# A change to a kernel

A Trainium2 kernel in Tile. Each change is traced through the code before it is run; then its result is given, and at the end why.

## The inputs

From the reference program:

~~~python
kernel_name = 'mk_conv_preact_d2_conv_nchw32_f4a4f8'
def setup_inputs(seed: int = 0):
    np.random.seed(seed)
    _w = jnp.asarray
    def _rec_inputs():
        import jax
        import jax.numpy as jnp
        _gk = jax.random.key(seed)
        x = 0.007807 + 0.1251 * jax.random.normal(jax.random.fold_in(_gk, 1), (32, 32, 128, 128), jnp.float32)
        return x
    x = _rec_inputs()
    def _L0_conv_setup():
        import jax, jax.numpy as jnp
        import numpy as np
        NUM_ITER = 5
        B_S, C, N_C = (32, 32, 128)
        key = jax.random.key(seed)
        X = jax.random.normal(key, (B_S, C, N_C, N_C), dtype=jnp.float32)
        A = jnp.einsum('bcij,bckj->bcik', X, X) / N_C
        A = A + 0.001 * jnp.eye(N_C, dtype=jnp.float32)
        return {'A': A}
    _L0_conv_all = _L0_conv_setup()
    _L0_conv_in = {k: v for k, v in _L0_conv_all.items() if k in ()}
    del _L0_conv_all
    def _L1_conv_setup():
        import jax, jax.numpy as jnp
        import numpy as np
        M1 = 32
        M2 = 32
        key = jax.random.key(seed)
        k1, k2, k3 = jax.random.split(key, 3)
        in_ch, out_ch = (32, 32)
        scale = 1.0 / (in_ch * out_ch)
        x = jax.random.normal(k1, (8, in_ch, 256, 256), dtype=jnp.float32)
        weights1 = scale * jax.random.uniform(k2, (in_ch, out_ch, M1, M2), dtype=jnp.float32)
        weights2 = scale * jax.random.uniform(k3, (in_ch, out_ch, M1, M2), dtype=jnp.float32)
        return {'x': x, 'weights1': weights1, 'weights2': weights2}
    _L1_conv_all = _L1_conv_setup()
    _L1_conv_in = {k: v for k, v in _L1_conv_all.items() if k in ('weights1', 'weights2', )}
    del _L1_conv_all
    return {
        "x": x,
        "L1_conv_weights1": _L1_conv_in["weights1"],
        "L1_conv_weights2": _L1_conv_in["weights2"],
    }
~~~

## The kernel

This version passes the check below.

~~~python
from contextlib import ExitStack
import concourse.bass as bass
import concourse.tile as tile
from concourse import mybir
from concourse.masks import make_identity
from concourse._compat import with_exitstack
F32 = mybir.dt.float32
AF = mybir.ActivationFunctionType
ALU = mybir.AluOpType
AX = mybir.AxisListType
PSUM = bass.MemoryType.PSUM
DRAM = bass.MemoryType.DRAM
P = 128
B = 32
C = 32
G = 16
LANES, LESS = 7, 4
FAR, NEAR = 20 / 7, 13 / 4
GROUPS = (21, 8, 3)
QA = 3 + 12 ** (1 / 3)
QR = 2 * QA - 9
QD = 39 / QA
EYE = 36 / 16
QS = EYE / QD
MS = -QA * QS
FIRST = GROUPS[0] - 1
NB = 8
EPS = 1e-5
K = 64
KK = 16
L = 32
T_FW = slice(0, 64)
T_FH = slice(64, 192)
T_IH = slice(192, 320)
T_IW = slice(320, 576)
T_COLS = 576
@with_exitstack
def conv_preact_kernel(
    ctx: ExitStack,
    tc: tile.TileContext,
    x: bass.AP,
    xt_in: bass.AP,
    wk: bass.AP,
    table: bass.AP,
    out: bass.AP,
):
    nc = tc.nc
    const = ctx.enter_context(tc.tile_pool(name="const", bufs=1))
    dram = ctx.enter_context(tc.tile_pool(name="dram", bufs=1, space=DRAM))
    tab = const.tile([P, T_COLS], F32, name="tab")
    nc.sync.dma_start(out=tab, in_=table)
    ident = const.tile([P, P], F32, name="ident")
    make_identity(nc, ident)
    eye1 = const.tile([P, 1, P], F32, name="eye")
    nc.vector.tensor_scalar_mul(eye1[:, 0, :], ident, EYE)
    eye = eye1.to_broadcast([P, 4, P])
    avg_mean = const.tile([P, P], F32, name="avg_mean")
    nc.vector.memset(avg_mean, -1.0 / 512)
    avg_v = const.tile([P, 1], F32, name="avg_v")
    nc.vector.memset(avg_v, 0.5 / (P * P))
    avg_0 = const.tile([P, 1], F32, name="avg_0")
    nc.vector.memset(avg_0, -P * P / 256)
    mid = [dram.tile([P, C, P], F32, name=f"mid{b}", tag=f"mid{b}") for b in range(B)]
    xs, od = [], []
    for i, n in enumerate(GROUPS):
        few = n <= NB
        shape = [KK // 2, P, n, 64] if few else [KK, P, B, 32]
        xs.append(dram.tile(shape, F32, name=f"xs{i}", tag=f"xs{i}"))
        shape = [KK, 4, 32, 8 * C] if few else [KK, 4, B, L * C]
        od.append(dram.tile(shape, F32, name=f"od{i}", tag=f"od{i}"))
    where = [(i, b) for i, n in enumerate(GROUPS) for b in range(n)]
    stp = ctx.enter_context(tc.tile_pool(name="stp", bufs=3))
    up = ctx.enter_context(tc.tile_pool(name="up", bufs=1))
    sp = ctx.enter_context(tc.tile_pool(name="sp", bufs=1))
    small = ctx.enter_context(tc.tile_pool(name="small", bufs=1))
    phase = ctx.enter_context(ExitStack())
    sets = phase.enter_context(tc.tile_pool(name="sets", bufs=1))
    ps8 = ctx.enter_context(tc.tile_pool(name="ps8", bufs=8, space=PSUM))
    first = ExitStack()
    early = first.enter_context(tc.tile_pool(name="early", bufs=1, side="right"))
    modes = inv = None
    diags, plain = [], []
    def change():
        nonlocal modes, inv, early
        first.close()
        early = None
        modes = ctx.enter_context(tc.tile_pool(name="modes", bufs=1, side="right"))
        inv = ctx.enter_context(tc.tile_pool(name="inv", bufs=1, side="right"))
        for i in range(2):
            diags.append(modes.tile([P, 2048], F32, name=f"diag{i}"))
            plain.append(modes.tile([P, 1024], F32, name=f"plain{i}"))
    tail = False
    def page(name):
        return modes.tile([P, 1024], F32, tag="page", name=name, bufs=3)
    def bank():
        return ps8.tile([P, 4, P], F32, tag="ps", name="ps")
    def root(v, n, tag, f=1.0):
        s0 = small.tile([P, n], F32, tag=f"{tag}_s0", name=f"{tag}_s0")
        nc.scalar.activation(s0, v, AF.Sqrt, scale=1.0 / (f * f))
        q = small.tile([P, n], F32, tag=f"{tag}_q", name=f"{tag}_q")
        nc.vector.reciprocal(q, s0)
        nc.vector.tensor_mul(q, q, v)
        nc.vector.scalar_tensor_tensor(q, q, 1.0 / (f * f), s0, ALU.mult, ALU.add)
        s = small.tile([P, n], F32, tag=f"{tag}_s", name=f"{tag}_s", bufs=2)
        nc.vector.tensor_scalar_mul(s, q, 0.5 * f)
        return s
    def moments(st, tag):
        per = st.shape[1] // G
        f = st.rearrange("p (g c) (e t) -> p g (c e) t", c=per, t=3)
        ms = small.tile([P, G], F32, tag=f"{tag}_ms", name=f"{tag}_ms")
        nc.vector.tensor_reduce(ms, f[:, :, :, 1], AX.X, ALU.add)
        yield
        pm = bank()[:, 0, 0:G]
        nc.tensor.matmul(pm, avg_mean, ms, start=True, stop=True)
        nm = small.tile([P, G], F32, tag=f"{tag}_nm", name=f"{tag}_nm", bufs=2)
        nc.vector.tensor_scalar_mul(nm, pm, 2 / per)
        d = small.tile([P, G, 2 * per], F32, tag=f"{tag}_d", name=f"{tag}_d")
        nc.vector.tensor_tensor(
            d, f[:, :, :, 1], nm[:, :, None].to_broadcast([P, G, 2 * per]), ALU.add
        )
        nc.vector.tensor_mul(d, d, d)
        nc.vector.scalar_tensor_tensor(d, d, 128.0 / per, f[:, :, :, 2], ALU.mult, ALU.add)
        return ms, nm, d
    kept = tc.keep_in_program_order
    def prep(b, made):
        st = small.tile([P, C, 6], F32, tag="a_st", name=f"a_st{b}", bufs=2)
        tiles = []
        def load(i):
            t = stp.tile([P, 4, P], F32, tag="xs", name=f"xs{b}_{i}")
            kept(nc.scalar.dma_start(out=t, in_=xt_in[b, :, 4 * i : 4 * i + 4, :]))
            tiles.append(t)
        for i in range(3):
            load(i)
        yield
        for i in range(C // 4):
            for c in range(4):
                nc.vector.bn_stats(st[:, 4 * i + c, :], tiles[i][:, c, :])
            yield
            if i + 3 < C // 4:
                load(i + 3)
        _, nm, d = yield from moments(st, "a")
        q = small.tile([P, C], F32, tag="a_qs", name=f"a_qs{b}")
        nc.vector.tensor_reduce(
            q, d.rearrange("p g (c e) -> p (g c) e", e=2), AX.X, ALU.add
        )
        yield
        pq = bank()[:, 0, 0:C]
        nc.tensor.matmul(pq, avg_mean, q, start=True, stop=True)
        v = small.tile([P, C + G], F32, tag="a_v", name=f"a_v{b}")
        nc.vector.tensor_scalar_mul(v[:, 0:C], pq, -512 / (P * P))
        yield
        vg = small.tile([P, G], F32, tag="a_vg", name=f"a_vg{b}")
        nc.vector.tensor_reduce(
            vg, v[:, 0:C].rearrange("p (g c) -> p g c", c=2), AX.X, ALU.add
        )
        nc.vector.tensor_scalar(v[:, C:], vg, 0.5, EPS, ALU.mult, ALU.add)
        s = root(v, C + G, "a_r")
        iv = small.tile([P, C + G], F32, tag="a_inv", name=f"a_inv{b}")
        nc.vector.reciprocal(iv, s)
        yield
        sc = small.tile([P, C], F32, tag="a_sc", name=f"a_sc{b}", bufs=2)
        nc.vector.tensor_scalar_mul(sc, iv[:, 0:C], MS / P)
        n = small.tile([P, G, 2], F32, tag="a_n", name=f"a_n{b}")
        nc.vector.tensor_tensor(
            n,
            s[:, 0:C].rearrange("p (g c) -> p g c", c=2),
            iv[:, C:, None].to_broadcast([P, G, 2]),
            ALU.mult,
        )
        nn = small.tile([P, C], F32, tag="a_nn", name=f"a_nn{b}")
        nc.vector.tensor_scalar_mul(
            nn, n.rearrange("p g c -> p (g c)"), P * (1.5 / EYE) ** 2
        )
        sn = root(nn, C, "a_t")
        scr = small.tile([P, C], F32, tag="a_scr", name=f"a_scr{b}", bufs=2)
        nc.vector.tensor_scalar_mul(scr, sc, QR * QS / MS)
        off = small.tile([P, G, 2], F32, tag="a_off", name=f"a_off{b}", bufs=2)
        nc.vector.tensor_tensor(
            off,
            scr.rearrange("p (g c) -> p g c", c=2),
            nm[:, :, None].to_broadcast([P, G, 2]),
            ALU.mult,
        )
        off = off.rearrange("p g c -> p (g c)")
        offm = small.tile([P, C], F32, tag="a_offm", name=f"a_offm{b}", bufs=2)
        nc.vector.tensor_scalar_mul(offm, off, MS / (QR * QS))
        made[b] = (nm, sc, offm, sn, scr, off)
        yield
    rooms = dict(b=(6, 2), xt=(10, 5), x=(4, 3), r=(4, 3), v=(3, 3), w=(3, 3), q=(3, 3), y=(4, 3))
    rooms.update(m=(3, 3), mb=(2, 1), t=(3, 2), y4=(2, 2), turn=(0, 3))
    turns = dict.fromkeys(rooms, 0)
    def four(tag, far):
        n, more = rooms[tag]
        if far:
            turns[tag] += 1
            if turns[tag] % (n + more) >= n:
                return early.tile([P, 4, P], F32, tag=tag + "_early", name=tag, bufs=more)
        return sets.tile([P, 4, P], F32, tag=tag, name=tag, bufs=n)
    def taken(ps, tag, far, f=1.0):
        t = four(tag, far)
        if f == 1.0:
            nc.scalar.copy(t, ps)
        else:
            nc.scalar.mul(t, ps, f)
        return t
    def plus(ps, f, t, tag, far):
        s = four(tag, far)
        nc.vector.scalar_tensor_tensor(s, ps, f, t, ALU.mult, ALU.add)
        return s
    def blocks(t):
        return t.rearrange("p c x -> p (c x)").rearrange("p (a c j) -> p a c j", a=4, c=4)
    def plus_eye(mb, far):
        r = four("r", far)
        if far:
            nc.gpsimd.tensor_tensor(
                blocks(r).rearrange("p a c j -> p c a j"),
                mb.rearrange("p c (a j) -> p c a j", a=4),
                eye.rearrange("p c (a j) -> p c a j", a=4),
                ALU.add,
            )
        else:
            nc.gpsimd.tensor_tensor(r, mb, eye, ALU.add)
        return r
    def products(lhsT, rhs):
        ps = bank()
        for j in range(4):
            nc.tensor.matmul(ps[:, j, :], lhsT[:, j], rhs[:, j], start=True, stop=True)
        return ps
    def transposed(t):
        ps = bank()
        for j in range(4):
            nc.tensor.transpose(ps[:, j, :], t[:, j, :], ident)
        return ps
    def is_far(b):
        return 0 < b < FIRST
    raw = {}
    def fetch(b, g):
        xt, t = four("xt", is_far(b)), four("b", is_far(b))
        kept(nc.scalar.dma_start(out=t, in_=x[b, :, 4 * g : 4 * g + 4, :]))
        kept(nc.scalar.dma_start(out=xt, in_=xt_in[b, :, 4 * g : 4 * g + 4, :]))
        raw[b, g] = xt, t
    norms = []
    def staged(b, g, nm, sc, offm, sn, scr, off):
        m = four("x", is_far(b))
        xt, mb = raw.pop((b, g))
        def on_scalar(t, x, offset, scale, c):
            c = slice(c, c + 1)
            kept(
                nc.scalar.activation(t, x, AF.Identity, bias=offset[:, c], scale=scale[:, c])
            )
        for j in range(4):
            c = 4 * g + j
            if j < 2 or not is_far(b):
                kept(
                    nc.gpsimd.tensor_scalar(
                        m[:, j, :],
                        xt[:, j, :],
                        nm[:, c // 2 : c // 2 + 1],
                        sc[:, c : c + 1],
                        ALU.add,
                        ALU.mult,
                    )
                )
            else:
                on_scalar(m[:, j, :], xt[:, j, :], offm, sc, c)
            on_scalar(mb[:, j, :], mb[:, j, :], off, scr, c)
            yield
        ready.append((xt, m, mb, plus_eye(mb, is_far(b))))
        yield
    def quartic(m, mb, r, far):
        v = plus(products(mb, m), -1 / (QA * QR * QS), m, "v", far)
        if far:
            t = four("turn", far)
            nc.vector.transpose(blocks(t), v.rearrange("p c (b i) -> p b c i", b=4))
            held = dram.tile([P, 512], F32, name="turn", tag="turn", bufs=8)
            kept(nc.sync.dma_start(out=held, in_=t.rearrange("p c x -> p (c x)")))
            yield
            w = four("w", far)
            wb = blocks(w).rearrange("p a c j -> p a (c j)")
            for b in range(4):
                rows = slice(32 * b, 32 * b + 32)
                src = held[:, P * b : P * b + P].rearrange("(a i) x -> i a x", a=4)
                kept(nc.sync.dma_start(out=wb[rows], in_=src))
            yield
            yield
            nc.gpsimd.tensor_tensor(w, w, r, ALU.add)
            w = blocks(w).rearrange("p a c j -> p c a j")
        else:
            yield
            w = plus(transposed(v), 1.0, r, "w", far)
        yield
        q = plus(products(v, w), 1 / (16 * QS * QS), eye, "q", far)
        yield
        if far:
            yield
        return q
    def newton(g, sn, xt, m, mb, r, far):
        q = yield from quartic(m, mb, r, far)
        y = taken(products(q, m), "y", far, 1 / MS)
        yield
        m = taken(products(q, y), "m", far, MS)
        yield
        mb = taken(transposed(m), "mb", far, QR * QS / MS)
        r = plus_eye(mb, far)
        yield
        q = yield from quartic(m, mb, r, far)
        pw, py = products(q, m), products(q, y)
        w, y = taken(pw, "t", far, 1 / MS), four("y4", far)
        for j in range(4):
            c = 4 * g + j
            nc.scalar.mul(y[:, j, :], py[:, j, :], sn[:, c : c + 1])
        yield
        t = plus(products(w, q), -0.5 * EYE / 1.5, eye, "t", far)
        yield
        if far:
            yield
        nc.vector.tensor_tensor(xt, products(t, y), xt, ALU.add)
        yield
    folds = {}
    settled = []
    def settle(b, g, st, xt):
        kept(nc.sync.dma_start(out=mid[b][:, 4 * g : 4 * g + 4, :], in_=xt))
        if g % 2 == 0:
            folds[b, g // 2] = sets.tile([P, 8, P], F32, tag="fold", name=f"fold{b}_{g}", bufs=3)
        f = folds[b, g // 2][:, 4 * (g % 2) : 4 * (g % 2) + 4, :]
        for half, op in enumerate((ALU.add, ALU.subtract)):
            nc.gpsimd.tensor_tensor(
                f[:, :, 64 * half : 64 * half + 64], xt[:, :, 0:64], xt[:, :, 64:128], op
            )
        for j in range(2):
            nc.vector.bn_stats(
                st[:, 2 * g + j, :], xt[:, 2 * j : 2 * j + 2, :].rearrange("p c h -> p (c h)")
            )
        settled.append((b, g))
        yield
    def forward(b, q, u):
        fs = [folds.pop((b, 2 * q + i)) for i in range(2)]
        ps = bank()
        out = ps.rearrange("p j x -> p (j x)").rearrange("p (c h) -> p c h", h=64)
        cos, sin = (slice(T_FW.start + 32 * i, T_FW.start + 32 * i + 32) for i in range(2))
        for i in (1, 0):
            rows = slice(64 * i + 32, 64 * i + 64)
            kept(
                nc.tensor.matmul(
                    out[rows, :, 1:64], tab[:, sin], fs[i][:, :, 65:128], start=True, stop=True
                )
            )
            rows = slice(64 * i, 64 * i + 32)
            kept(
                nc.tensor.matmul(out[rows], tab[:, cos], fs[i][:, :, 0:64], start=True, stop=True)
            )
        for i in (1, 0):
            rows = slice(64 * i + 32, 64 * i + 64)
            kept(
                nc.tensor.matmul(
                    out[rows, :, 0], tab[:, cos], fs[i][:, :, 64], start=True, stop=True
                )
            )
        sw = sp.tile([P, 4, P], F32, tag="sp", name="sw", bufs=2)
        nc.scalar.copy(sw, ps)
        yield
        ps = transposed(sw)
        for i in range(2):
            c = 8 * q + 4 * i
            nc.scalar.copy(
                u[:, :, :, c : c + 4].rearrange("h s l c -> h (s l) c"),
                ps[:, :, 64 * i : 64 * i + 64].rearrange("h c m -> h m c"),
            )
        yield
    def spectrum(b, u, st):
        uv = u.rearrange("h s (t e l) c -> h s e t (l c)", e=2, l=4)
        ps = [bank() for _ in range(2)]
        for s in range(2):
            for i in range(2):
                for e in range(2):
                    rows = slice(64 * i, 64 * i + 64)
                    nc.tensor.matmul(
                        ps[i][64 * e : 64 * e + 64, 0:2, :],
                        tab[rows, T_FH.start + s * K : T_FH.start + (s + 1) * K],
                        uv[rows, s, e],
                        start=(s == 0),
                        stop=(s == 1),
                    )
        z = sp.tile([P, 4, P], F32, tag="sp", name="z", bufs=2)
        for i in range(2):
            nc.scalar.copy(
                z.rearrange("p t (l i c) -> p (t l) i c", i=2, c=G)[:, :, i, :],
                ps[i].rearrange("p a x -> p (a x)")[:, 0:256].rearrange("p (m c) -> p m c", c=G),
            )
        yield
        ms, _, d = yield from moments(st, "b")
        yield
        q = small.tile([P, G], F32, tag="b_qs", name=f"b_qs{b}")
        nc.vector.tensor_reduce(q, d, AX.X, ALU.add)
        qr = small.tile([P, 8, G], F32, tag="b_qr", name=f"b_qr{b}")
        nc.vector.tensor_copy(qr, q[:, None, :].to_broadcast([P, 8, G]))
        mr = small.tile([P, 2, G], F32, tag="b_mr", name=f"b_mr{b}")
        nc.vector.tensor_copy(mr, ms[:, None, :].to_broadcast([P, 2, G]))
        yield
        pv = bank()[:, 0, :]
        nc.tensor.matmul(
            pv[:, 0:1], qr.rearrange("p l g -> p (l g)"), avg_v, start=True, stop=True
        )
        nc.tensor.matmul(
            pv[0:C, 1:2], mr.rearrange("p c g -> p (c g)"), avg_0, start=True, stop=True
        )
        v = small.tile([P, 2], F32, tag="b_v", name=f"b_v{b}")
        nc.vector.tensor_scalar(v[:, 0:1], pv[:, 0:1], 1.0, EPS, ALU.mult, ALU.add)
        nc.vector.tensor_copy(v[0:C, 1:2], pv[0:C, 1:2])
        yield
        s = root(v[:, 0:1], 1, "b_r", 256.0)
        r = small.tile([P, 1], F32, tag="b_inv", name=f"b_inv{b}")
        nc.vector.reciprocal(r, s)
        yield
        ps = transposed(z)
        spec = sp.tile([P, 4, P], F32, tag="sp", name=f"spec{b}", bufs=2)
        spec = spec.rearrange("p a x -> p (a x)").rearrange("p (k q t) -> p k q t", q=4, t=8)
        nc.scalar.activation(
            spec.rearrange("p k q t -> p t (k q)"),
            ps.rearrange("p t (e k) -> p (t e) k", e=2),
            AF.Identity,
            scale=r,
        )
        nc.vector.scalar_tensor_tensor(
            spec[0:C, 0, 0, 0:1], v[0:C, 1:2], r[0:C], spec[0:C, 0, 0, 0:1], ALU.mult, ALU.add
        )
        yield
        i, j = where[b]
        kept(
            nc.sync.dma_start(
                out=xs[i][:, :, j, :].rearrange("k p m -> p k m"),
                in_=spec.rearrange("p (k e) q t -> p k (e q t)", e=KK // xs[i].shape[0]),
            )
        )
        yield
    def wide_products(i):
        n = GROUPS[i]
        wts = [t.rearrange("p (l q t o) -> p l q t o", l=4, q=4, t=4) for t in diags]
        xks = [t.rearrange("p (b m) -> p b m", b=B) for t in plain]
        def load(step):
            kk, h = divmod(step, 2)
            for l4 in range(4):
                rows = slice(32 * l4, 32 * l4 + 32)
                kept(nc.sync.dma_start(out=wts[h][rows, l4], in_=wk[kk, rows, h]))
            if not h:
                kept(nc.sync.dma_start(out=xks[kk % 2][:, 0:n, :], in_=xs[i][kk, :, 0:n, :]))
        def store(kk, om):
            kept(
                nc.sync.dma_start(
                    out=od[i][kk].rearrange("q b x -> (q b) x"),
                    in_=om,
                )
            )
        for t in diags + plain:
            nc.gpsimd.memset(t, 0.0)
        load(0)
        load(1)
        done = None
        for step in range(2 * KK):
            yield
            kk, h = divmod(step, 2)
            wt, xk = wts[h], xks[kk % 2]
            if not h:
                om = page(f"om{i}_{kk}")
            pm = bank()
            for t in range(4):
                for q in range(4):
                    nc.tensor.matmul(
                        pm[32 * q : 32 * q + 32, t, :],
                        xk[:, :, 8 * q + 4 * h + t],
                        wt[:, :, q, t, :],
                        start=True,
                        stop=True,
                    )
            nc.scalar.copy(
                om.rearrange("p (o l) -> p o l", l=L)[:, :, 16 * h : 16 * h + 16],
                pm.rearrange("p t (l o) -> p o (t l)", l=4),
            )
            if done and not h:
                store(*done)
            if h:
                done = kk, om
            if step + 2 < 2 * KK:
                load(step + 2)
        store(*done)
        yield
    def small_products(i):
        n = GROUPS[i]
        parts = [slice(32 * q, 32 * q + 4 * n) for q in range(4)] if n < NB else [slice(0, P)]
        size = 4 * n * 64
        xks = [
            t[:, size * j : size * j + size].rearrange("p (b m) -> p b m", m=64)
            for t in diags
            for j in range(2048 // size)
        ]
        wts = [t.rearrange("p (e q t o) -> p e q t o", e=2, q=4, t=4) for t in plain] + late_wts
        def load_weights(kk):
            if kk < 2 or not late:
                kept(nc.sync.dma_start(out=wts[kk % len(wts)], in_=wk[kk]))
        def load_spectra(k2):
            for l4 in range(4):
                rows = slice(32 * l4, 32 * l4 + 32)
                kept(
                    nc.sync.dma_start(
                        out=xks[k2 % len(xks)][rows, n * l4 : n * l4 + n, :],
                        in_=xs[i][k2, rows, 0:n, :],
                    )
                )
        def store(k2, om):
            for rows in parts:
                kept(
                    nc.sync.dma_start(
                        out=od[i][2 * k2 : 2 * k2 + 2].rearrange("e q b x -> (q b) e x")[rows],
                        in_=om.rearrange("p (e x) -> p e x", e=2)[rows],
                    )
                )
        for t in diags:
            nc.gpsimd.memset(t, 0.0)
        for kk in range(2):
            load_weights(kk)
        for k2 in range(len(xks)):
            load_spectra(k2)
        done = None
        for kk in range(KK):
            yield
            k2, e = divmod(kk, 2)
            wt, xk = wts[kk % len(wts)], xks[k2 % len(xks)]
            if not e:
                pm = bank()
            for t in range(8):
                for q in range(4):
                    nc.tensor.matmul(
                        pm[32 * q : 32 * q + 4 * n, 2 * e + t // 4, 32 * (t % 4) : 32 * (t % 4) + 32],
                        xk[:, :, 32 * e + 8 * q + t],
                        wt[:, t // 4, q, t % 4, :],
                        start=True,
                        stop=True,
                    )
            if kk + len(wts) < KK:
                load_weights(kk + len(wts))
            if done and not e:
                store(*done)
            if e:
                om = page(f"om{i}_{k2}")[:, 0:512]
                for j, rows in enumerate(parts):
                    copy = nc.vector.tensor_copy if j % 2 else nc.scalar.copy
                    copy(om[rows], pm.rearrange("p a x -> p (a x)")[rows])
                done = k2, om
                if k2 + len(xks) < KK // 2:
                    load_spectra(k2 + len(xks))
        store(*done)
        yield
    obs = {}
    yts = {}
    def load_products(b):
        if b < B and b not in obs:
            g, n = where[b]
            few = GROUPS[g] <= NB
            ob = page(f"or{b}") if few else inv.tile([P, 1024], F32, tag="ob", name=f"ob{b}", bufs=2)
            if few:
                src, dst = od[g][:, :, n : 4 * GROUPS[g] : GROUPS[g], :].rearrange("k q l x -> (k q) l x"), "p (l x) -> p l x"
            else:
                src, dst = od[g][:, :, n, :].rearrange("k q x -> (k q) x"), "p (l x) -> p (l x)"
            for e in range(2):
                kept(nc.sync.dma_start(out=ob[64 * e : 64 * e + 64].rearrange(dst, l=4), in_=src))
            obs[b] = ob
    def load_input(b, e):
        if b >= B or (b, e) in yts:
            return
        yts[b, e] = []
        for i in range(2):
            o = 16 * e + 8 * i
            turn = len(yts) + i
            if late and turn % 2:
                y = late[0].tile([P, 8, P], F32, tag="yt_late", name=f"yt{b}_{o}", bufs=8)
            else:
                y = inv.tile([P, 8, P], F32, tag="yt", name=f"yt{b}_{o}", bufs=6)
            kept(nc.sync.dma_start(out=y, in_=mid[b][:, o : o + 8, :]))
            yts[b, e].append(y)
    stores = []
    def store():
        while stores:
            b, o, y = stores.pop(0)
            kept((nc.scalar if tail else nc.sync).dma_start(out=out[b, :, o : o + 8, :], in_=y))
    sums = []
    def unfold():
        while sums:
            b, o, y, d = sums.pop(0)
            engine = nc.vector if tail and o % 16 else nc.gpsimd
            for half, op in enumerate((ALU.subtract, ALU.add)):
                yh = y[:, :, 64 * half : 64 * half + 64]
                engine.tensor_tensor(yh, yh, d, op)
            stores.append((b, o, y))
    def inverse(b):
        more = where[b][1] < GROUPS[where[b][0]] - 1
        load_products(b)
        load_input(b, 0)
        yield
        ob = obs[b]
        if GROUPS[where[b][0]] <= NB:
            ob = inv.tile([P, 1024], F32, tag="ob", name=f"ob{b}", bufs=2)
            nc.scalar.copy(
                ob.rearrange("p (o t l) -> p o t l", t=8, l=4),
                obs[b].rearrange("p (l t o) -> p o t l", l=4, t=8),
            )
        ob = ob.rearrange("p (e j m) -> p e j m", e=2, j=4)
        if more:
            load_products(b + 1)
        pg = [bank() for _ in range(2)]
        for j in range(4):
            for e in range(2):
                rows = slice(64 * e, 64 * e + 64)
                nc.tensor.matmul(
                    pg[e][:, j, :], ob[rows, e, j, :], tab[rows, T_IH], start=True, stop=True
                )
        gts = []
        for e in range(2):
            gts.append(inv.tile([P, 4, P], F32, tag="gt", name=f"gt{b}_{e}", bufs=3))
            nc.scalar.copy(gts[e], pg[e])
        unfold()
        yield
        for e in range(2):
            store()
            py = [bank().rearrange("p j x -> p (j x)") for _ in range(4)]
            py = [p.rearrange("p (s c h) -> p s c h", s=2, h=64) for p in py]
            cos, sin = (slice(T_IW.start + P * i, T_IW.start + P * i + P) for i in range(2))
            for s, table, h, g in (
                (0, cos, slice(0, 64), slice(0, 64)),
                (1, sin, slice(1, 64), slice(65, 128)),
                (1, cos, slice(0, 1), slice(64, 65)),
            ):
                for i in range(4):
                    rows = slice(32 * i, 32 * i + 32)
                    nc.tensor.matmul(
                        py[i][:, s, :, h],
                        tab[rows, table],
                        gts[e][rows, :, g],
                        start=True,
                        stop=True,
                    )
            d = page(f"d{b}_{e}").rearrange("p (c h) -> p c h", h=64)
            for i in range(2):
                for j in range(2):
                    n = 2 * (1 - i) + j
                    nc.scalar.copy(d[:, 4 * n : 4 * n + 4, :], py[n][:, 1])
                for j in range(2):
                    y = yts[b, e][i][:, 4 * j : 4 * j + 4, :]
                    y = y.rearrange("p c (s h) -> p c s h", s=2)
                    half = py[2 * i + j][:, 0, :, None, :].to_broadcast([P, 4, 2, 64])
                    nc.vector.tensor_tensor(y, half, y, ALU.add)
                unfold()
                sums.append((b, 16 * e + 8 * i, yts[b, e][i], d[:, 8 * i : 8 * i + 8, :]))
                if not i:
                    yield
            if not e:
                load_input(b, 1)
            elif more:
                load_input(b + 1, 0)
            yield
        if not more:
            unfold()
            yield
            store()
    made = {}
    preps = []
    posts = []
    specs = []
    prods = []
    backs = []
    def step(queue):
        if queue and next(queue[0], queue) is queue:
            queue.pop(0)
    late = []
    late_wts = []
    lanes = [None] * LANES
    due = 0
    todo = [(b, g) for b in range(B) for g in range(C // 4)]
    fetches = list(todo)
    stages = list(todo)
    ready = []
    ended = {}
    def stage():
        b, g = stages.pop(0)
        if g == 0:
            while b not in made:
                step(preps)
            if b + 1 < B:
                preps.append(prep(b + 1, made))
        norms.append(staged(b, g, *made[b]))
        if fetches:
            fetch(*fetches.pop(0))
    def end(b, g, xt):
        if g == 0:
            u = up.tile([P, 2, L, G], F32, tag="u", name=f"u{b}")
            st = small.tile([P, G, 6], F32, tag="b_st", name=f"b_st{b}", bufs=2)
            ended[b] = (u, st)
        u, st = ended[b]
        posts.append(settle(b, g, st, xt))
        if g % 4 == 3:
            posts.append(forward(b, g // 4, u))
        if g == C // 4 - 1:
            posts.append(last(b, u, st))
    def last(b, u, st):
        specs.append(spectrum(b, u, st))
        i, n = where[b]
        if n == GROUPS[i] - 1:
            specs.append(follow(i))
        return
        yield
    def follow(i):
        prods.append((small_products if GROUPS[i] <= NB else wide_products)(i))
        backs.append(finish(prods))
        for b in range(B):
            if where[b][0] == i:
                backs.append(inverse(b))
        yield
    def finish(queue):
        while queue:
            yield
    preps.append(prep(0, made))
    fetch(*fetches.pop(0))
    stage()
    fetch(*fetches.pop(0))
    rounds = 0
    while todo or any(lanes) or posts or specs or prods or backs:
        tail = not todo and not any(lanes)
        if early and len(settled) >= FIRST * (C // 4):
            change()
        if tail and not posts and not late:
            phase.close()
            late.append(ctx.enter_context(tc.tile_pool(name="late", bufs=1)))
            for kk in range(2, KK):
                late_wts.append(late[0].tile([P, 2, 4, 4, C], F32, name=f"wt{kk}_late"))
                nc.gpsimd.dma_start(out=late_wts[-1], in_=wk[kk])
        for i in range(LANES):
            step(norms)
            far = todo and is_far(todo[0][0])
            room = lanes[i] is None and (far or LANES - lanes.count(None) < LESS)
            if todo and room and rounds >= due:
                due = max(due, rounds - 1) + (FAR if far else NEAR)
                while norms:
                    step(norms)
                b, g = todo.pop(0)
                xt = ready[0][0]
                lanes[i] = (b, g, xt, newton(g, made[b][3], *ready.pop(0), far))
                if stages:
                    stage()
            if lanes[i] is not None:
                b, g, xt, steps = lanes[i]
                if next(steps, lanes) is lanes:
                    lanes[i] = None
                    end(b, g, xt)
            if i == 1:
                step(preps)
            if i == 2 or tail:
                step(specs)
            if i == 3 or tail:
                step(posts)
            if i == 0 or tail:
                step(prods)
            if i == 0 and (rounds % 5 or len(ended) > B - 6) or tail and not (posts or specs):
                step(backs)
        rounds += 1
def _order():
    import numpy as np
    return np.concatenate([np.arange(65), np.arange(127, 64, -1)])
def _table():
    import numpy as np
    k = np.concatenate([np.arange(32), np.arange(96, 128)]).reshape(4, KK).T.reshape(K)
    n = _order()
    row = 2 * np.pi * (np.outer(n, k) % P) / P
    col = 2 * np.pi * (np.outer(n, np.arange(L)) % P) / P
    t = np.zeros((P, T_COLS))
    t[:, T_FW] = np.concatenate([np.cos(col), np.sin(col)], 1)
    half = np.concatenate([np.cos(row), -np.sin(row)], 1)[0:64]
    half[0] = np.concatenate([k % 2 == 0, k % 2 == 1])
    t[:, T_FH] = np.tile(half, (2, 1))
    half = np.concatenate([np.cos(row)[0:64], np.sin(row)[0:64]])
    half[0], half[64] = k % 2 == 0, -(k % 2)
    t[:, T_IH] = np.tile(half.T, (2, 1))
    t[:, T_IW] = np.tile(np.concatenate([np.cos(col).T, np.sin(col).T], 1) / (P * P), (4, 1))
    return t.astype(np.float32)
_OUT = (B, P, C, P)
def kernel(**inputs):
    import numpy as np
    import concourse.bacc as bacc
    from concourse.bass_utils import run_bass_kernel_spmd
    nc = bacc.Bacc("TRN2", target_bir_lowering=False, num_devices=1)
    order = _order()
    x = np.asarray(inputs["x"])[:, :, order][..., order]
    w = np.stack([np.asarray(inputs[f"L1_conv_weights{i}"]) for i in (1, 2)])
    w = w.reshape(2, G, 2, 2, 4, 4, 2, KK, 2, 4, 4).transpose(7, 10, 2, 1, 8, 0, 6, 9, 3, 5, 4)
    arrays = {
        "in_x": np.ascontiguousarray(x.transpose(0, 2, 1, 3)),
        "in_xt": np.ascontiguousarray(x.transpose(0, 3, 1, 2)),
        "in_wk": np.ascontiguousarray(w).reshape(KK, P, 2, 4, 4, C),
        "in_table": _table(),
    }
    aps = {
        n: nc.dram_tensor(n, a.shape, mybir.dt.from_np(a.dtype), kind="ExternalInput").ap()
        for n, a in arrays.items()
    }
    args = [aps[f"in_{n}"] for n in ("x", "xt", "wk", "table")]
    args.append(nc.dram_tensor("out", _OUT, F32, kind="ExternalOutput").ap())
    with tile.TileContext(nc) as tc:
        conv_preact_kernel(tc, *args)
    r = run_bass_kernel_spmd(nc, [arrays], core_ids=[0])
    out = np.empty((B, C, P, P), np.float32)
    out[:, :, order[:, None], order[None, :]] = r.results[0]["out"].transpose(0, 2, 3, 1)
    return out
~~~

## The check

Each version is built for the chip and then run in the instruction-level simulator with its race detector on. The run must end, and the outputs must be finite and agree with the reference within bounds. A version can fail by a data race, a semaphore race, a deadlock, NaN or inf, wrong values, a read of memory that it has not written, or a refusal by the build. The simulator fills memory that was never written with NaN and refuses most reads of bytes that still belong to an earlier tile. Tile gives a tile its slot at its first write; tiles of one tag take their slots in the order in which the code first writes them, while other ready work may be reordered; a deadlock over slots is found when the kernel is built.

## Change 1, to the kernel above

~~~diff
--- before.py
+++ after.py
@@ -14,8 +14,8 @@
 B = 32
 C = 32
 G = 16
-LANES, LESS = 7, 4
-FAR, NEAR = 20 / 7, 13 / 4
+LANES, LESS = 9, 5
+FAR, NEAR = 27 / 9, 25 / 5
 GROUPS = (21, 8, 3)
 QA = 3 + 12 ** (1 / 3)
 QR = 2 * QA - 9
@@ -101,7 +101,7 @@
         nc.vector.reciprocal(q, s0)
         nc.vector.tensor_mul(q, q, v)
         nc.vector.scalar_tensor_tensor(q, q, 1.0 / (f * f), s0, ALU.mult, ALU.add)
-        s = small.tile([P, n], F32, tag=f"{tag}_s", name=f"{tag}_s", bufs=2)
+        s = small.tile([P, n], F32, tag=f"{tag}_s", name=f"{tag}_s", bufs=3)
         nc.vector.tensor_scalar_mul(s, q, 0.5 * f)
         return s
     def moments(st, tag):
@@ -186,8 +186,8 @@
         nc.vector.tensor_scalar_mul(offm, off, MS / (QR * QS))
         made[b] = (nm, sc, offm, sn, scr, off)
         yield
-    rooms = dict(b=(6, 2), xt=(10, 5), x=(4, 3), r=(4, 3), v=(3, 3), w=(3, 3), q=(3, 3), y=(4, 3))
-    rooms.update(m=(3, 3), mb=(2, 1), t=(3, 2), y4=(2, 2), turn=(0, 3))
+    rooms = dict(b=(5, 2), xt=(10, 5), x=(4, 3), r=(5, 2), v=(3, 3), w=(3, 2), q=(3, 2), y=(4, 3))
+    rooms.update(m=(4, 2), mb=(2, 2), t=(3, 2), y4=(2, 2), turn=(0, 4))
     turns = dict.fromkeys(rooms, 0)
     def four(tag, far):
         n, more = rooms[tag]
@@ -267,53 +267,54 @@
             yield
         ready.append((xt, m, mb, plus_eye(mb, is_far(b))))
         yield
-    def quartic(m, mb, r, far):
+    def quartic(m, mb, r, far, wide):
         v = plus(products(mb, m), -1 / (QA * QR * QS), m, "v", far)
         if far:
             t = four("turn", far)
-            nc.vector.transpose(blocks(t), v.rearrange("p c (b i) -> p b c i", b=4))
+            form = "p c (b i) -> p b c i" if wide else "p c (i b) -> p b c i"
+            nc.vector.transpose(blocks(t), v.rearrange(form, b=4))
             held = dram.tile([P, 512], F32, name="turn", tag="turn", bufs=8)
             kept(nc.sync.dma_start(out=held, in_=t.rearrange("p c x -> p (c x)")))
-            yield
+            yield from rest
             w = four("w", far)
             wb = blocks(w).rearrange("p a c j -> p a (c j)")
-            for b in range(4):
-                rows = slice(32 * b, 32 * b + 32)
-                src = held[:, P * b : P * b + P].rearrange("(a i) x -> i a x", a=4)
-                kept(nc.sync.dma_start(out=wb[rows], in_=src))
-            yield
-            yield
+            if wide:
+                for b in range(4):
+                    rows = slice(32 * b, 32 * b + 32)
+                    src = held[:, P * b : P * b + P].rearrange("(a i) x -> i a x", a=4)
+                    kept(nc.sync.dma_start(out=wb[rows], in_=src))
+            else:
+                src = held.rearrange("(a i) (b x) -> (i b) a x", a=4, b=4)
+                kept(nc.sync.dma_start(out=wb, in_=src))
+            yield from rest
             nc.gpsimd.tensor_tensor(w, w, r, ALU.add)
             w = blocks(w).rearrange("p a c j -> p c a j")
         else:
-            yield
+            yield from rest
             w = plus(transposed(v), 1.0, r, "w", far)
-        yield
+        yield from rest
         q = plus(products(v, w), 1 / (16 * QS * QS), eye, "q", far)
-        yield
-        if far:
-            yield
+        yield from rest
         return q
+    rest = (None, None)
     def newton(g, sn, xt, m, mb, r, far):
-        q = yield from quartic(m, mb, r, far)
+        q = yield from quartic(m, mb, r, far, False)
         y = taken(products(q, m), "y", far, 1 / MS)
-        yield
+        yield from rest
         m = taken(products(q, y), "m", far, MS)
-        yield
+        yield from rest
         mb = taken(transposed(m), "mb", far, QR * QS / MS)
         r = plus_eye(mb, far)
-        yield
-        q = yield from quartic(m, mb, r, far)
+        yield from rest
+        q = yield from quartic(m, mb, r, far, True)
         pw, py = products(q, m), products(q, y)
         w, y = taken(pw, "t", far, 1 / MS), four("y4", far)
         for j in range(4):
             c = 4 * g + j
             nc.scalar.mul(y[:, j, :], py[:, j, :], sn[:, c : c + 1])
-        yield
+        yield from rest
         t = plus(products(w, q), -0.5 * EYE / 1.5, eye, "t", far)
-        yield
-        if far:
-            yield
+        yield from rest
         nc.vector.tensor_tensor(xt, products(t, y), xt, ALU.add)
         yield
     folds = {}
@@ -668,7 +669,7 @@
     prods = []
     backs = []
     def step(queue):
-        if queue and next(queue[0], queue) is queue:
+        while queue and next(queue[0], queue) is queue:
             queue.pop(0)
     late = []
     late_wts = []
@@ -735,8 +736,9 @@
         for i in range(LANES):
             step(norms)
             far = todo and is_far(todo[0][0])
-            room = lanes[i] is None and (far or LANES - lanes.count(None) < LESS)
-            if todo and room and rounds >= due:
+            under_way = [is_far(lane[0]) for lane in lanes if lane]
+            room = far or under_way.count(False) + 0.6 * under_way.count(True) < LESS
+            if lanes[i] is None and todo and room and rounds >= due:
                 due = max(due, rounds - 1) + (FAR if far else NEAR)
                 while norms:
                     step(norms)
@@ -756,9 +758,9 @@
                 step(specs)
             if i == 3 or tail:
                 step(posts)
-            if i == 0 or tail:
+            if i == 0 and rounds % 3 or tail:
                 step(prods)
-            if i == 0 and (rounds % 5 or len(ended) > B - 6) or tail and not (posts or specs):
+            if i == 0 and rounds % 2 or tail and not (posts or specs):
                 step(backs)
         rounds += 1
 def _order():
~~~

### Trace

**1. Hunks in order.**
- a. `LANES, LESS = 9, 5`, `FAR, NEAR = 3, 5`: lane count and start spacing.
- b. `root`: tags `a_r_s`, `a_t_s`, `b_r_s` go from 2 to 3 slots.
- c. `rooms`: slot counts in `sets` and `early`.
- d. `quartic` gains `wide`. The narrow form uses `(i b)` in `nc.vector.transpose` and one DMA from `held` into `wb`.
- e. `rest = (None, None)`: every stage of `quartic` and `newton` but the last of `newton` yields twice.
- f. `step` uses `while`.
- g. `room` weights far lanes by 0.6.
- h. `prods` steps on `rounds % 3`, `backs` on `rounds % 2`.

**2. Narrow turn, values.**
- The view `"p c (i b) -> p b c i"` puts v's column 4i+b at position (b,c,i).
- The Trainium skill, "VectorE: DVE Perf Modes", says this transpose works in 32×32 blocks. So `t[32a+i, b, c, j] = v[32a+j, c, 4i+b]`, and `held[(a i), (b c j)]` holds the same.
- `"(a i) (b x) -> (i b) a x"` sends that element to partition 4i+b at (a,c,j), so `w[p,a,c,j] = v[32a+j,c,p]`. This is the transpose, in the block layout that `plus_eye` gives `r`.
- Can `(i b)` merge? i steps 512 elements and b steps 128 with count 4, and 4·128 = 512. It is one dim of step 128 and count 128.
- The SBUF side is `wb` with partitions in dim 0. All 512 columns of `w` are written before the GpSimd add.
- The transpose input now has innermost step 4. The Trainium skill does not say whether that is restricted. The values are right.

**3. Space.**
- `sets` slots before: 6+10+4+4+3+3+3+4+3+2+3+2 = 47. After: 5+10+4+5+3+3+3+4+4+2+3+2 = 48, which is +2048 B per partition.
- `early` before: 2+5+3+3+3+3+3+3+3+1+2+2+3 = 36. After: 2+5+3+2+3+2+2+3+2+2+2+2+4 = 34.
- First phase: `sets` 96 + fold 12 + `early` 68 KiB, a net decrease of 2 KiB.
- After `change()`: `sets` 108; `modes` 16+8+12 = 36; `inv` 8+24+6 = 38; `stp` 6; `up` 4; `sp` 4 KiB. That is 200704 B. `const` is 2304+512+512+512+32+32 = 3904 B, giving 204608 B.
- `small`, padded to 32 B per slot:
  - a-side: 1536+64+128+256+128+192+64+(192+192+576)+192+256+128+128+(128+128+384)+256+256+256 = 5440.
  - b-side: 768+64+128+128+64+512+128+32+(32+32+96)+32 = 2016.
- Total 212064 B. The Trainium skill, "SBUF — State Buffer", leaves about 208 KiB = 212992 B, so about 900 B remain. It fits narrowly if that figure is the real limit.

**4. Lane length against lane count.** Each `yield from rest` costs two rounds.
- Far `quartic` has 4 rests, 8 rounds. Far `newton` is 8+6+8+4+1 = 27 yields. The 28th `next` ends it, in round s+27, after the room check of that round.
- The lane is therefore reusable at s+28. Nine lanes give one start per 28/9 rounds, slightly slower than `FAR`, and `lanes[i] is None` gates this.
- Near `newton` is 6+6+6+4+1 = 23 yields. Starts 5 apart give at most 5 under way, matching `LESS`.

**5. Slot lifetimes, far lanes.** Rounds are counted from the start s, with starts about 3 apart.
- First `quartic`: `v` at 0, `w` at 2, add at 4, `q` at 6.
- Then `y` at 8, `m` at 10, `mb` and `r` at 12.
- Second `quartic`: `v` at 14, `w` at 16, add at 18, `q` at 20.
- Then `t` and `y4` at 22, second `t` at 24, final add at 26.

| Tag | Lifetime | Live tiles | Slots |
|---|---|---|---|
| `q` | 6→10, 20→24 | about 3 | 5 |
| `w` | 2→6, 16→20 | about 3 | 5 |
| `v` | 0→6, 14→20 | 4 to 5 | 6 |
| `y` | 8→22 | 5 | 7 |
| `m` | 10→22 | 4 to 5 | 6 |
| `r` | staged (−3)→4, 12→18 | about 5 to 6 | 7 |
| `x` | −3→8 | 4 to 5 | 7 |
| `t` | 22→24, 24→26 | 2 to 3 | 5 |
| `xt` | fetched (−6)→`settle` at about 28 | 12 to 13 | 15 |

`four` sends allocations to `sets` and `early` in the ratio n to more. For `q`, turns 0–2 go to `sets` and 3–4 to `early`, so five successive allocations find five slots. For `xt`, runs of 10 and 5 cover 13 live tiles.

**6. Slot lifetimes, near lanes**, `sets` only, starts 5 apart.
- Stages: `v`0, `w`2, `q`4, `y`6, `m`8, `mb`/`r`10, `v`12, `w`14, `q`16, `t`/`y4`18, `t`20, final add 22.
- `y` lives 6→18, 3 live of 4. `m` lives 8→18, of 4. `mb` lives 10→12, of 2. `v` lives 4 rounds twice, of 3.
- `y4` lives 18→22. The next lane allocates at 23, within 2.
- `xt`: 5 lanes, 2 fetched ahead and 1 in `posts` make 8 of 10.
- `b`: `fetch` runs two ahead and the tile is last read at round 0, so 3 to 4 of 5.

**7. Transitions.**
- Batch 0→1: near lanes start at 0, 5, …, 35, and far starts follow at 40, 43, 46.
  - `y`: near tiles live 36–48 and 41–53. Far allocations come at 48, 51, 54, 57, with turns 1, 2, 3 in `sets` and turn 4 in `early`. At 54 only far tiles remain, 3 of 4.
  - `xt` in `sets` at round 43: near lanes from 20, 25, 30, 35, far lanes from 40, 43, plus two fetched. That is 8, rising to about 9 as near lanes settle, within 10.
- Batch 19→20: with nine far lanes 0.6·9 = 5.4 blocks a start, and eight give 4.8 and allow one. The `due` spacing of 5 then holds.
  - Far `xt` tiles in `sets` could number up to 9, plus fetched near tiles, which would pass 10. The count is computed from the turns. `fetch` of batches 1–19 makes 152 turns. Turns 145–149 go to `early` (mod 15 gives 10–14) and 150–152 go to `sets`. The last nine far tiles are turns 144–152, so only four lie in `sets`. The worry closes.
  - `y`: turns 150–152 mod 7 are 3, 4, 5, so the last two go to `early`.
- `change()` waits for `FIRST * (C // 4)` settled groups, so every far lane has likely ended before `early` closes.

**8. Per-batch scalars.**
- `prep(b+1)` is queued at `stage` of (b,0). It has about 14 yields at one step a round, against 24 or more rounds per batch.
- `sn` of batch b−1 is read until 22 rounds after its last lane starts, while `prep(b+1)` writes its own `sn` about 13 rounds after `stage` of (b,0). Three are live, and hunk b supplies three slots.
- `nm`, `sc`, `scr`, `off` and `offm` of b−1 are read only in `staged`, which is drained before (b,0) is staged.

**9. `step` with `while`.**
- An exhausted generator now hands the same call to the next one. Queue order is kept.
- `posts` needs 8+4 steps per batch against at least 24 rounds.
- `u` has one slot. `spectrum(b)` reads it in its first step, one round after `last`, well before `forward(b+1, 0)` about 12 rounds later.
- `finish(prods)` still holds every `inverse` behind its products.

**10. Slower `prods` and `backs`.**
- The `page` tag has 3 slots. During `small_products(2)`, `om` and the held `done` are one tile and take one, and `d` takes one.
- `d` is read in `unfold`, and its second half is read one `backs` step later. At the next `d`, the live set is old `d`, new `d`, and `done`.
- `store(*done)` is issued at e=0, before the next `om` at e=1, so `om` holds only one slot across yields. The total is 3.
- The order of `om` allocation: with two `d` never live across a yield except at `if not i: yield`, `unfold()` has already released the older one there. It fits.
- Every PSUM `bank()` except `pm` is consumed before its yield. `pm` spans one `prods` step, now up to two rounds, and holds one of 8 slots.

**11. Weighing.** No certain fault was found. The remaining risks, in order, are a slot deadlock in an untraced interleaving, the 900 B space margin, and refusal of the strided transpose. The riskiest new access is the single DMA from `held`, closed by `"(a i) (b x) -> (i b) a x"`, whose merge is exact. A pass is expected.

Verdict before the run: it passes the check (chance of passing: 66 in 100).

### Result

The version passed the check.

## Why change 1 passed

A near version deadlocked:

~~~text
DeadlockException: Deadlock detected!
Tile m_22717 (needed by I-22718, InstActivation from kernel.py::204) is waiting for a slot of tag 'm' (without tag= or offset=, a tile's tag is its name) of pool 'sets' (bufs=3); all of that tag's slots are held by m_22350, m_22526, m_22637.
If the tiles on a line above must be live at the same time, raise bufs= for their tag or give some of them another tag.
  line 807, in kernel: with tile.TileContext(nc) as tc:
~~~

From that version to this one:

~~~diff
--- before.py
+++ after.py
@@ -188,5 +188,5 @@
         yield
     rooms = dict(b=(5, 2), xt=(10, 5), x=(4, 3), r=(5, 2), v=(3, 3), w=(3, 2), q=(3, 2), y=(4, 3))
-    rooms.update(m=(3, 3), mb=(2, 2), t=(3, 2), y4=(2, 2), turn=(0, 4))
+    rooms.update(m=(4, 2), mb=(2, 2), t=(3, 2), y4=(2, 2), turn=(0, 4))
     turns = dict.fromkeys(rooms, 0)
     def four(tag, far):
~~~

The place that decides is tag `m` in pool `sets` at the change from batch 19 to batch 20. The rule comes from the message: tiles of a tag that are live together need that many slots. The routing comes from the code: `four` sends a far tile to `early` only when `turns[tag] % (n + more) >= n`, and near tiles always go to `sets`.

Counted by hand (not run): the 152 far lanes end with turns 150, 151 and 152, which are 0, 1 and 2 mod 6 and so land in `sets`. These lanes start at rounds 503, 506 and 509, and hold `m` over rounds 513–525, 516–528 and 519–531. The first near lane starts at 512 (0.6·8 = 4.8 < 5) and writes `m` at 520, the fourth live tile.

With `m=(3, 3)` this is likely m_22717 waiting on m_22350, m_22526 and m_22637. The cycle likely closes through tag `ps`: the releasing `products(q, m)` takes its bank after the near lane's `transposed(m)`, which needs the waiting tile. The build gave no program.

`m=(4, 2)` supplies the fourth slot. `room` delays the second near start to 519, so its `m` comes at 527, after 525, and the count stays at four.

The trace in hindsight. Steps 4 to 7 decided it, but step 7 counted only `xt` and `y` at batch 19→20 and skipped `m`, which fills 4 of 4 slots.

Step 7, "The `due` spacing of 5 then holds": after the start at 512, `due` is 516; `room` (1 + 0.6·7 = 5.2) holds the next start to 519.

Step 10, "Every PSUM `bank()` except `pm` is consumed before its yield": the four `py` banks of `inverse` span `if not i: yield`, so five of 8 can be held.

Steps 5 to 7, `xt` "fetched (−6)", "2 fetched ahead" and "That is 8, rising to about 9": a start of group n stages n+1 and fetches n+3, so three tiles are ahead. `xt` in `sets` is 9 at round 43 and fills 10 of 10 at rounds 52 and 55.

Step 3's sums recount to 212064 B. The pass settles slots, space and the build's acceptance of the strided transpose; chip behaviour is not run.

To carry over. When lane pacing or slot counts change and a tag is split over two pools by a turn counter, count every tag's live tiles per pool at the point where one routing gives way to the other. Use the counter's final residues and the real start rounds, not the steady-state total.
